# A change to a kernel

A Trainium2 kernel in raw Bass. Each change is traced through the code before it is run; then its result is given, and at the end why.

## The inputs

From the reference program:

~~~python
kernel_name = 'mk_adaln_d1_jaxref_r8_ed8d82'
~~~

The reference program's inputs, by name, type and shape:

~~~text
L0_attn_x: float32 [1, 1024, 256]
L0_attn_Wq: float32 [256, 256]
L0_attn_bq: float32 [256]
L0_attn_Wk: float32 [256, 256]
L0_attn_bk: float32 [256]
L0_attn_Wv: float32 [256, 256]
L0_attn_bv: float32 [256]
L0_attn_Wo: float32 [256, 256]
L0_attn_bo: float32 [256]
L0_attn_slopes: float32 [16]
L0_ffn_router_w: float32 [16, 256]
L0_ffn_expert_bias: float32 [16]
L0_ffn_gate_proj: float32 [16, 256, 224]
L0_ffn_up_proj: float32 [16, 256, 224]
L0_ffn_down_proj: float32 [16, 224, 256]
L0_c: float32 [1, 256]
L0_wmod: float32 [256, 1536]
~~~

## The kernel

This version passes the check below. Parts that the changes do not touch are left out, as marked.

~~~python
from contextlib import ExitStack
import numpy as np
import concourse.bass as bass
from concourse import mybir
F32 = mybir.dt.float32
BF16 = mybir.dt.bfloat16
U32 = mybir.dt.uint32
I32 = mybir.dt.int32
ALU = mybir.AluOpType
ACT = mybir.ActivationFunctionType
AX_X = mybir.AxisListType.X
P = 128
T = 1024
NT = T // P
E = 256
KE = E // P
H = 16
D = E // H
G = 4
QG = T // G
H_LOOP = 14
N_SUM = H_LOOP * NT
CH = 512
NCH = T // CH
TC = CH // P
NU = NCH * NT
LN_EPS = 1e-5
GATE_MIN = 0.25
HT = P // D
Q_PARTS = (0, 1, 0, 1, 2, 0)
K_PARTS = (0, 0, 1, 1, 0, 2)
R_MX = 4 * D
R_QK = 6 * D
# ... lines 34 to 38 left out
SLOTS = 2
# ... lines 40 to 42 left out
N_PROJ = {(-2, 1): 2, (-2, 2): 2, (-2, 3): 2, (-1, 0): 2}
NX = 16
TOPK = 4
INTER = 224
IH = INTER // 2
WARM_LOAD = 14
WARM_GATHER = 10
NTAB = 48
OWN_DVE = (0, 2, 4, 6)
# ... lines 52 to 57 stand in the diff
    i = np.arange(P)[:, None]
    dist = -np.abs(i - (np.arange(W_DIST)[None, :] - DIST0)).astype(np.float32)
    c = (np.arange(P) % NT)[:, None]
    j = np.arange(T)[None, :]
    same = (j // P) == c
    alibi_key = np.where(same, 0, -np.abs(j - P * c)).astype(np.float32)
    alibi_sign = np.sign(np.arange(NT)[None, :] - c).astype(np.float32)
    pick = np.zeros((P, G * (D + 1)), np.float32)
    for g in range(G):
        for d in range(D + 1):
            pick[32 * g + d, (D + 1) * g + d] = 1.0
    t = np.arange(T)
    rows = [((t // P) % TC == k) * 1.0 for k in range(TC)]
    qrows = np.stack(rows * 3 + [r * (t % P) for r in rows] * 3)
    return {
        "ident": np.eye(P, dtype=np.float32),
        "dist": dist,
        "alibi_key": alibi_key,
        "alibi_sign": alibi_sign,
# ... lines 77 to 85 stand in the diff
def on_partitions(ap, n):
    return bass.AP(ap.tensor, ap.offset, [[0, n]] + [list(a) for a in ap.ap])
def adaln_block(nc, a, out):
    with ExitStack() as ctx:
        def sb(name, shape, dt=F32):
            return ctx.enter_context(nc.sbuf_tensor(name, shape, dt))
        def sem(name):
            return ctx.enter_context(nc.semaphore(name))
        def dram(name, shape, dt):
            return nc.dram_tensor(name, shape, dt, kind="Internal").ap()
        q_rows = dram("q_rows", [H, 6 * D, T], BF16)
        k_rows = dram("k_rows", [H, 6 * D, T], BF16)
        al_rows = dram("al_rows", [6, H * NT, T], BF16)
        os_rows = dram("os_rows", [H_LOOP, 2 * D, T], F32)
        inv_rows = dram("inv_rows", [H_LOOP, T], F32)
        xn_rows = dram("xn_rows", [T, E], F32)
        z_rows = dram("z_rows", [TOPK * T, E], F32)
        w_gu = sb("w_gu", [P, NX, KE, 2 * INTER])
        w_dn = sb("w_dn", [P, NX, 2, E])
        flat_gu = w_gu[:].rearrange("p x k n -> p (x k n)")
        flat_dn = w_dn[:].rearrange("p x k n -> p (x k n)")
        def carver(flat):
            used = [0]
            def carve(shape, dt=F32):
                n = int(np.prod(shape[1:])) * (1 if dt in (F32, U32, I32) else 2) // (1 if dt in (F32, U32, I32) else 4)
# ... lines 111 to 131 left out
        rw_raw = early([NX, E])
        x_sb = sb("x_sb", [P, NT, E])
        hT = sb("hT", [P, KE, T])
        wo_sb = sb("wo_sb", [P, KE, E])
        cond = sb("cond", [P, KE])
        cond_silu = sb("cond_silu", [P, KE])
        cond_bc = sb("cond_bc", [P, KE, P])
        modc = sb("modc", [P, 4, KE])
        gates = sb("gates", [P, 2, E])
        qk_bias = sb("qk_bias", [P, 2, KE])
        q_bias_s = sb("q_bias_s", [P, KE])
# ... lines 143 to 154 stand in the diff
        mv = sb("mv", [P, NT, 2])
        std = sb("std", [P, NT])
        rstd = sb("rstd", [P, NT])
        al_sign = sb("al_sign", [P, NT])
        sign_part = sb("sign_part", [P, 3, NT], BF16)
        v_all = sb("v_all", [P, NT, E])
        q_st = sb("q_st", [P, SLOTS, T], BF16)
        k_st = sb("k_st", [P, NCH, SLOTS, T], BF16)
        qx = sb("qx", [P, 2, T], BF16)
        kx = sb("kx", [P, 2, CH], BF16)
        v_st = sb("v_st", [P, 2, NT, 32])
        bias_t = sb("bias_t", [P, 2, W_DIST])
# ... lines 167 to 171 left out
        probs = sb("probs", [P, 4, T])
        o_sb = sb("o_sb", [P, 2, QG])
        rsum = sb("rsum", [P, 2, G])
        attn_l = sb("attn_l", [P, 2, G, 2 * D])
        sum_c = sb("sum_c", [N_SUM, P])
        attT = sb("attT", [P, KE, T])
        inv = hT
        al_rest = attT[:, 0, :]
        xn = v_all
# ... lines 181 to 193 stand in the diff
        over = late([P, NX, NT])
        n_tiles = late([P, NX])
        ends = late([P, NX])
        starts = late([P, NX])
        pos = late([P, NT, TOPK])
# ... lines 199 to 209 stand in the diff
        exp_i = late([1, NTAB], I32)
        late = carver(probs[:].rearrange("p s n -> p (s n)"))
        xg = late([P, 4, E])
        xT = late([P, 2, KE, P])
        silu = late([P, 2, INTER])
        hid = late([P, 2, INTER])
        hidT = late([P, 2, 2, P])
# ... lines 217 to 224 stand in the diff
        z_sb += [v_all[:, TC * n:TC * n + TC, :].rearrange("p t e -> p (t e)") for n in range(2)]
        z_sb = [z.rearrange("p (j e) -> p j e", j=TOPK) for z in z_sb]
        ps = ctx.enter_context(nc.psum_tensor("ps", [P, 8, CH], F32))
        pick = route[:, 0:G * (D + 1)]
        ps_max = [ps[:, 2 * b:2 * b + 2, :] for b in range(2)]
        ps_st = [ps[:, 4 + b, :] for b in range(3)]
        ps_o = ps[:, 7, 0:QG]
        ps_m = ps[0:NT, 7, QG:QG + P]
        ps_ot = ps[:, 0, 0:2 * G * (D + 1)].rearrange("p (b g d) -> p b g d", b=2, g=G)
        ps_turn = [ps[P - 2 * D:P, 4 + n, :] for n in range(2)]
# ... lines 235 to 254 left out
        act_evac = sem("act_evac")
# ... lines 256 to 289 left out
        pv_done = sem("pv_done")
# ... lines 291 to 308 left out
        w_done = sem("w_done")
        y1_ready = sem("y1_ready")
        x2_done = sem("x2_done")
        var2_done = sem("var2_done")
        stats_done = sem("stats_done")
        std2_done = sem("std2_done")
        rstd2_done = sem("rstd2_done")
        xn_done = [sem("xn_done0"), sem("xn_done1")]
        xn_stored = sem("xn_stored")
# ... lines 318 to 332 stand in the diff
        xgT_ready = sem("xgT_ready")
        xT_act = sem("xT_act")
        xT_dve = sem("xT_dve")
        gu_ready = sem("gu_ready")
        silu2_done = sem("silu2_done")
        hid_done = sem("hid_done")
        hidT_ready = sem("hidT_ready")
        hidT_evac = sem("hidT_evac")
        y_ready = sem("y_ready")
# ... lines 342 to 349 left out
        WQ, WK, MODA, XT, Q0, K0, WV, WO, MODB, GATE, V0, Q1, K1 = 0, 1, 2, 3, 7, 9, 11, 12, 13, 14, 15, 19, 21
        N_GROUPS = 23
        emptied_by = (["dve"] * 3 + ["act", "dve"] * 2 + ["act"] * 16)
        bank_of = [0, 1, 2, 3, 4, 5, 6, 7, 2, 3, 4, 5, 6, 2, 3, 4, 5, 6, 7, 4, 5, 6, 4]
        def count(group, engine):
            return sum(e == engine for e in emptied_by[:group + 1])
        def wait_emptied(eng, group):
            s = dve_evac if emptied_by[group] == "dve" else act_evac
# ... lines 358 to 362 left out
        def steps(step):
            for c in range(-2, H):
                step(c)
        def maxima(c, p):
            g, q = (c + 1, 6) if p == 0 else (c + 2, 2 * p - 2)
            return (g, q) if 0 <= g < H else None
        def own_unit(j):
            return NCH * j + j // TC
# ... lines 371 to 378 left out
        def store_term(eng, w, f, first, last, g):
            rows, part = ((q_rows, Q_PARTS[g]), (k_rows, K_PARTS[g]))[w]
            return eng.dma_start(rows[first:last, D * g:D * g + D, :],
                                 qk_part[D * first - P * f:D * last - P * f, w, f, part, :])
        @block.sync
        def _(sp):
# ... lines 385 to 388 left out
            sp.dma_start(ident[:], a["ident"]).then_inc(ident_in, 16)
# ... lines 390 to 400 left out
            sp.dma_start(q_st[R_QK:R_QK + R_AL], a["query_rows"].bitcast(BF16).unsqueeze(1).broadcast_to([R_AL, SLOTS, T])).then_inc(rows_in, 16)
            sp.dma_start(k_st[R_QK + R_AL:R_ALL].rearrange("p c s n -> p (c s) n"),
                         a["one_rows"].bitcast(BF16).unsqueeze(1).broadcast_to([R_M, NCH * SLOTS, T])).then_inc(rows_in, 16)
            def store_head(h, w):
                rows, p0 = (q_rows, k_rows)[w], D * h
                for k in range(2):
                    src = (qk_part[p0:p0 + D, 0, 0, 0:2, :] if w == 0 else
                           qk_part[p0:p0 + D, 1, 0, k:k + 1, :].broadcast_to([D, 2, T]))
                    sp.dma_start(rows[h, 2 * D * k:2 * D * k + 2 * D, :].rearrange("(g r) t -> r g t", g=2),
# ... lines 410 to 419 left out
            def load_st(h):
                s = h % SLOTS
                sp.dma_start(q_st[0:R_QK, s, :], q_rows[h]).then_inc(st_in[s], 16)
                for ch in range(NCH):
                    sp.dma_start(k_st[0:R_QK, ch, s, :], k_rows[h]).then_inc(st_in[s], 16)
            def load_al(h):
                s = h % SLOTS
                for ch in range(NCH):
                    sp.dma_start(k_st[R_QK:R_QK + R_AL, ch, s, :],
# ... lines 429 to 447 left out
            def store_o(h):
                sp.wait_ge(o_evac, h + 1)
                sp.dma_start(os_rows[h].rearrange("r (g n) -> g r n", g=G), o_sb[:, h % 2, :]).then_inc(o_stored[h % 2], 16)
            def place_rows(g):
                sp.wait_ge(m_done, g + 1)
                for r in range(R_M):
                    to = R_QK + R_AL + r
                    sp.dma_start(q_st[to:to + 1, g % SLOTS, :].rearrange("p (i x) -> p i x", i=NT),
                                 m_row[:, r, :]).then_inc(m_in, 16)
            def step(c):
                if c == H - 2:
                    store_o(c - 1)
                if 2 <= c + 1 < H:
# ... lines 461 to 469 left out
                if 0 <= c + 1 < H:
                    place_rows(c + 1)
                if 2 <= c + 3 < H:
                    if c == -1:
                        sp.wait_ge(qk_terms, 16 * 8)
                    if c + 3 == HT:
                        sp.wait_ge(qk_stored[2], 16 * 12)
                    sp.wait_ge(max_used, NT * c + 2 * NT)
                    load_max(c + 3)
                if c == -1:
# ... lines 480 to 485 stand in the diff
                             xn[:, TC * hf:TC * hf + TC, :]).then_inc(xn_stored, 16)
            for s in range(4):
                sp.wait_ge(scattered[s], 16 * len(range(s, MAX_TILES, 4)))
            for t in range(NT):
                sp.dma_start(z_sb[t], z_rows.rearrange("(j t p) e -> p t j e", p=P, j=TOPK)[:, t]).then_inc(z_in[t], 16)
            for t in range(NT):
                if t in SUM_DVE:
                    sp.wait_ge(acc_done, SUM_DVE.index(t) + 1)
# ... lines 494 to 498 left out
        def _(act):
# ... lines 500 to 513 left out
            for ch in range(NCH):
                g = XT + KE * ch
                act.wait_ge(pe_group, g + 1)
                act.activation(hT[:, 0, CH * ch:CH * ch + CH], ps[:, bank_of[g], :], ACT.Identity,
                               bias=modc[:, 0, 0:1], scale=modc[:, 1, 0:1]).then_inc(act_evac, 1)
            def evac_qk(n, g, w, f, ch):
# ... lines 520 to 523 left out
                act.activation(qk_f[:, n % 2], ps[:, bank_of[g], :], ACT.Identity, bias=bias,
                               scale=D ** -0.5 if w == 0 else 1.0).then_inc(act_evac, 1)
                act.wait_ge(act_evac, count(g, "act"))
                act.copy(qk_part[:, w, f, 0, CH * ch:CH * ch + CH], qk_f[:, n % 2]).then_inc(qk_first, 1)
            def second_part(n, w, f, ch):
                act.wait_ge(qk_rest, n + 1)
                act.copy(qk_part[:, w, f, 1, CH * ch:CH * ch + CH], qk_r[:, n % 2]).then_inc(qk_second, 1)
# ... lines 531 to 537 left out
            act.wait_ge(consts_in, 16 * 4)
            act.wait_ge(q_bias_done, 1)
            for n in range(4):
                evac_qk(n, Q0 + n, n // 2, 0, n % 2)
            for w in range(2, 4):
                act.wait_ge(pe_group, WV + w - 1)
                act.copy(wT[:, w].rearrange("p k f -> p (k f)"), ps[:, bank_of[WV + w - 2], :]).then_inc(act_evac, 1)
            act.wait_ge(dist_in, 16)
            act.wait_ge(slopes_in, 16)
# ... lines 547 to 553 stand in the diff
                act.wait_ge(pe_group, V0 + g + 1)
                act.copy(v_all[:, 2 * g:2 * g + 2, :].rearrange("p t e -> p (t e)"), ps[:, bank_of[V0 + g], :]).then_inc(act_evac, 1)
                act.wait_ge(qk_second, 4)
                for w in range(2):
                    store_term(act, w, 0, 2, HT, g).then_inc(qk_terms, 16)
            make_bias_t(1)
            call_table(ACT.Exp)
            for n in range(4, 8):
                evac_qk(n, Q1 + n - 4, (n - 4) // 2, 1, n % 2)
                if 4 < n < 7:
                    second_part(n - 1, (n - 5) // 2, 1, (n - 1) % 2)
            def part_rows(g):
# ... lines 566 to 568 left out
                act.copy(m_f[:], ps_m).then_inc(m_copied, 1)
# ... lines 570 to 572 left out
            def step(c):
                for u in range(NU):
                    j, ch = u // NCH, u % NCH
                    if c >= 0:
# ... lines 577 to 580 left out
                        if ch == 0 and 4 * c + (j - 4) // 2 + 1 > 0:
                            act.wait_ge(pv_done, 4 * c + (j - 4) // 2 + 1)
# ... lines 583 to 586 left out
                    if u == 3 and 1 <= c + 1 < H:
# ... lines 588 to 590 left out
            def evac_o(h):
                act.wait_ge(pv_done, 4 * h + 4)
                if h >= 2:
                    act.wait_ge(o_stored[h % 2], 16 * (h // 2))
                act.copy(o_sb[:, h % 2, :], ps_o).then_inc(o_evac, 1)
            steps(step)
            evac_o(H - 1)
            def root(hf):
                act.wait_ge(var2_done, hf + 1)
                act.activation(std[:, TC * hf:TC * hf + TC], std[:, TC * hf:TC * hf + TC], ACT.Sqrt).then_inc(std2_done, 1)
            call_table(ACT.Sqrt)
            act.wait_ge(turned, 1)
            act.copy(attT[P - 2 * D:P, 1, 0:CH], ps_turn[0]).then_inc(att_act, 1)
            root(0)
            act.wait_ge(rstd2_done, 1)
            for t in range(TC):
                act.activation(xn[:, t, :], x_sb[:, t, :], ACT.Identity, bias=shift2[:, t:t + 1],
                               scale=rstd[:, t:t + 1]).then_inc(xn_done[0], 1)
            root(1)
            for g in range(4):
                hf, k = g // KE, g % KE
# ... lines 612 to 617 stand in the diff
            call_table(ACT.Silu)
            def tile(i, c):
                k = 4 * i + c if isinstance(i, int) else None
                if k is None or k + 1 < MAX_TILES:
                    act.wait_ge(xgT_ready, at(i, c + 1) + 1)
                    if k is None or k + 1 >= 2:
                        act.wait_ge(gu_ready, at(i, c + 1) - 1)
                    act.activation(xT[:, (c + 1) % 2, 0, :], ps[:, 0, 0:P], ACT.Identity,
                                   bias=modc[:, 2, 0:1], scale=modc[:, 3, 0:1]).then_inc(xT_act, 1)
                if k is None or 0 <= k - 1 < MAX_TILES:
# ... lines 628 to 630 left out
                    act.copy(hidT[0:IH, (c - 1) % 2], ps[0:IH, 4 + (c - 1) % 2, 0:2 * P].rearrange("p (a n) -> p a n", a=2)).then_inc(hidT_evac, 1)
# ... lines 632 to 638 left out
            for t in SUM_POOL:
                act.wait_ge(z_in[t], 16)
                for j in range(TOPK):
# ... lines 642 to 644 left out
        def _(pool):
            pool.dma_start(al_sign[:], a["alibi_sign"]).then_inc(sign_in, 16)
            pool.dma_start(slope_hc[:], bass.AP(a["slopes"].tensor, a["slopes"].offset, [[1, H], [0, NT], [1, 1]])).then_inc(sign_in, 16)
            pool.dma_start(slopes[:], on_partitions(a["slopes"], P)).then_inc(slopes_in, 16)
            for n, b in enumerate(("bq", "bk")):
                pool.dma_start(qk_bias[:, n, :], a[b].rearrange("(k p) -> p k", p=P), allow_slow_non_contiguous=True).then_inc(consts_in, 16)
            pool.dma_start(v_bias[:], on_partitions(a["bv"], P)).then_inc(consts_in, 16)
            pool.dma_start(o_bias[:], on_partitions(a["bo"], P)).then_inc(consts_in, 16)
            pool.dma_start(x_bias[:], on_partitions(a["expert_bias"], P)).then_inc(late_in, 16)
            pool.dma_start(triangle[:].rearrange("p a b -> p (a b)"), a["triangle"].bitcast(BF16)).then_inc(late_in, 16)
            pool.dma_start(route[:], a["route"]).then_inc(late_in, 16)
            pool.memset(v_st[:], 0.0).then_inc(v_init, 1)
            pool.wait_ge(v_init, 1)
            pool.memset(v_st[:, :, :, D:2 * D], 1.0).then_inc(v_init, 1)
# ... lines 659 to 666 left out
            def stage_v(h):
                if h >= 2:
                    pool.wait_ge(pv_done, 4 * h - 4)
                pool.tensor_copy(v_st[:, h % 2, :, 0:D], v_all[:, :, D * h:D * h + D]).then_inc(v_staged, 1)
            chain = [0]
            def link(ins):
                chain[0] += 1
                ins.then_inc(pool_chain, 1)
                pool.wait_ge(pool_chain, chain[0])
# ... lines 676 to 698 left out
            for g in range(4):
                pool.wait_ge(act_evac, count(V0 + g, "act"))
                last = pool.tensor_tensor(v_all[:, 2 * g:2 * g + 2, :], v_all[:, 2 * g:2 * g + 2, :],
                                          v_bias[:].unsqueeze(1).broadcast_to([P, 2, E]), ALU.add)
# ... lines 703 to 720 left out
            pool.tensor_scalar(modc[:, 3, :], modc[:, 3, :], 1.0, None, ALU.add).then_inc(raw_mod, 1)
            def gate_signs():
                pool.wait_ge(act_evac, count(GATE, "act"))
                link(pool.tensor_scalar(gsign[:], gates[:], 0.0, 2.0, ALU.is_ge, ALU.mult))
                link(pool.tensor_scalar(gsign[:], gsign[:], -1.0, None, ALU.add))
# ... lines 726 to 728 left out
            def gate_output():
                link(pool.tensor_tensor(gates[:], gabs[:], gsign[:], ALU.mult))
                pool.wait_ge(act_evac, count(WO, "act"))
                pool.tensor_tensor(wo_sb[:], wT[:, 3], gates[:, 0:1, :].broadcast_to([P, KE, E]), ALU.mult).then_inc(wo_done, 1)
            def add_o_bias():
                link(pool.tensor_tensor(o_bias[:], o_bias[:], gates[:, 0, :], ALU.mult))
                pool.wait_ge(xh_done, NT)
                pool.tensor_tensor(x_sb[:], x_sb[:], o_bias[:].unsqueeze(1).broadcast_to([P, NT, E]), ALU.add).then_inc(xg_done, 1)
# ... lines 737 to 742 left out
            def join_heads():
                for s in range(2):
                    pool.wait_ge(o_stored[s], 16 * H_LOOP // 2)
                half = P // D
                pool.dma_start(sum_c[:], os_rows[:, D, :].rearrange("h (a n) -> h a n", n=P)).then_inc(sums_in, 16)
                pool.dma_start(attT[:, 0, :], os_rows[0:half, 0:D, :]).then_inc(att_in, 16)
                pool.dma_start(attT[0:D * (H_LOOP - half), 1, :], os_rows[half:H_LOOP, 0:D, :]).then_inc(att_in, 16)
# ... lines 750 to 752 left out
                for k, (first, last) in enumerate(((0, half), (half, H_LOOP))):
                    pool.dma_start(inv[0:(last - first) * D, k, :],
                                   inv_rows[first:last].unsqueeze(1).broadcast_to([last - first, D, T])).then_inc(att_in, 16)
            def step(c):
                if 1 <= c and c + 1 < H:
                    stage_v(c + 1)
                if 0 <= c and c + 3 < H:
                    make_bias_d(c + 3)
                if 1 <= c + 1 < H:
                    split_rows(c + 1)
                if 0 <= c and c + 3 < H:
                    make_bias_p(c + 3)
                if 0 <= c < 3:
                    pool.wait_ge(qk_split, 8)
                    for w in range(2):
                        for g in (2 * c, 2 * c + 1):
                            store_term(pool, w, 1, HT, H, g).then_inc(qk_stored[2], 16)
# ... lines 770 to 786 left out
                if c == H - 2:
# ... lines 788 to 790 left out
            def first_expert(c):
                return max(0, min(c, H - 3) - C_EXP) + max(0, c - H + 3) * 3
            steps(step)
            load_expert(H - 1)
# ... lines 795 to 802 left out
            def scatter(n):
                pool.wait_ge(y_evac, n + 1)
                pool.indirect_dma_start(z_rows, bass.IndirectOffsetOnAxis(ap=tab_i[:, n, 1:2].bitcast(U32), axis=0),
                                        y_sb[:, n % 4, :], None, bounds_check=TOPK * T - 1,
# ... lines 807 to 816 left out
            for n, t in enumerate(SUM_POOL):
                for j in range(TOPK):
                    pool.wait_ge(z_scaled, TOPK * n + j + 1)
                    ins = pool.tensor_tensor(x_sb[:, t, :], x_sb[:, t, :], z_sb[t][:, j, :], ALU.add)
                    if j < TOPK - 1:
# ... lines 822 to 824 left out
        def _(dve):
# ... lines 826 to 828 left out
            def link(ins):
                chain[0] += 1
                ins.then_inc(dve_chain, 1)
                dve.wait_ge(dve_chain, chain[0])
# ... lines 833 to 840 left out
            dve.tensor_scalar(std[:], mv[:, :, 1], LN_EPS, None, ALU.add).then_inc(var_done, 1)
# ... lines 842 to 846 left out
            for w in range(2):
                dve.wait_ge(pe_group, WQ + w + 1)
                dve.tensor_copy(wT[:, w].rearrange("p k f -> p (k f)"), ps[:, bank_of[WQ + w], :]).then_inc(dve_evac, 1)
# ... lines 850 to 855 left out
            dve.tensor_copy(al_part[:, 3:6, :].rearrange("p g (j n) -> p g j n", n=P),
                            sign_part[:].unsqueeze(3).broadcast_to([P, 3, NT, P])).then_inc(sign_done, 1)
            dve.wait_ge(pe_group, MODA + 1)
            dve.tensor_copy(modc[:, 0:2, :].rearrange("p m k -> p (m k)"), ps[:, bank_of[MODA], 0:2 * KE]).then_inc(dve_evac, 1)
            dve.wait_ge(dve_evac, MODA + 1)
            dve.tensor_scalar(modc[:, 1, :], modc[:, 1, :], 1.0, None, ALU.add).then_inc(mod_done, 1)
            dve.wait_ge(mod_done, 1)
            for ch in range(NCH):
                g = XT + KE * ch + 1
                dve.wait_ge(pe_group, g + 1)
                dve.tensor_scalar(hT[:, 1, CH * ch:CH * ch + CH], ps[:, bank_of[g], :], modc[:, 1, 1:2], modc[:, 0, 1:2],
                                  ALU.mult, ALU.add).then_inc(dve_evac, 1)
            dve.tensor_copy(cond_bc[:], cond_silu[:].unsqueeze(2).broadcast_to([P, KE, P])).then_inc(bc_done, 1)
            dve.wait_ge(consts_in, 16 * 4)
            dve.tensor_scalar(q_bias_s[:], qk_bias[:, 0, :], D ** -0.5, None, ALU.mult).then_inc(q_bias_done, 1)
# ... lines 871 to 879 left out
            def step(c):
                for p in range(NT // 2):
# ... lines 882 to 888 left out
                    if c == H - 2 and p == 3:
                        invert_sums()
                    if c == H - 1 and p == 2:
                        normalise_last(H - 2)
                    if c == H - 1 and p == 3:
                        dve.wait_ge(att_in, 16 * 4)
                        normalise(slice(0, P), 0)
                        normalise(slice(0, P - 2 * D), 1)
            def row_max(g, q):
# ... lines 898 to 905 left out
                dve.tensor_tensor_reduce(
                    junk[:, n % 2, :], ps_max[n % 2].rearrange("p b n -> p (b n)"), bias_t[:, g % 2, off:off + T], 1.0, -3.0e38,
                    ALU.add, ALU.max, mx[:, g % 2, q:q + 1]).then_inc(max_used, 1)
            def own_tile(c, j):
# ... lines 910 to 914 left out
                dve.tensor_tensor(bank[:, t * P:t * P + P], bank[:, t * P:t * P + P], bias_d[:, c % D_SLOTS, :],
                                  ALU.add).then_inc(own_done, 1)
# ... lines 917 to 919 left out
            def normalise_last(h):
                dve.wait_ge(ot_ready, h - H_LOOP + 1)
                link(dve.reciprocal(rsum[:], ps_ot[:, :, :, D]))
                n = D * (h - H_LOOP)
                dve.tensor_tensor(attn_l[:, :, :, n:n + D], ps_ot[:, :, :, 0:D],
                                  rsum[:].unsqueeze(3).broadcast_to([P, 2, G, D]), ALU.mult).then_inc(att_last, 1)
# ... lines 926 to 928 left out
            normalise_last(H - 1)
            dve.wait_ge(turned, 2)
            dve.tensor_copy(attT[P - 2 * D:P, 1, CH:T], ps_turn[1]).then_inc(att_dve, 1)
            dve.wait_ge(xg_done, 1)
            def residual(t):
                dve.wait_ge(y1_ready, t + 1)
                dve.tensor_tensor(x_sb[:, t, :], ps[:, y1_banks[t % 4], 0:E], x_sb[:, t, :], ALU.add).then_inc(x2_done, 1)
                dve.wait_ge(x2_done, t + 1)
                dve.bn_stats(stats[:, t, :], x_sb[:, t, :]).then_inc(stats_done, 1)
            def variance(hf):
                dve.wait_ge(stats_done, TC * hf + TC)
                for n in range(TC * hf, TC * hf + TC):
                    last = dve.bn_aggr(mv[:, n, :], stats[:, n, :])
                link(last)
                dve.tensor_scalar(std[:, TC * hf:TC * hf + TC], mv[:, TC * hf:TC * hf + TC, 1], LN_EPS, None,
                                  ALU.add).then_inc(var2_done, 1)
# ... lines 945 to 954 left out
            residual(7)
            variance(1)
            dve.wait_ge(std2_done, 2)
            link(dve.reciprocal(rstd[:, TC:NT], std[:, TC:NT]))
            for t in range(TC, NT):
                dve.tensor_scalar(xn[:, t, :], x_sb[:, t, :], mv[:, t, 0:1], rstd[:, t:t + 1],
                                  ALU.subtract, ALU.mult).then_inc(xn_done[1], 1)
            col = [G * (D + 1)]
# ... lines 963 to 974 stand in the diff
                link(last)
                for t in range(TC * hf, TC * hf + TC):
                    last = dve.max_index(top8_i[:, t, :], top8[:, t, :], logits[:, t, :])
                link(last)
                r = slice(TC * hf, TC * hf + TC)
# ... lines 980 to 987 stand in the diff
            link(dve.tensor_reduce(top_s, top_e, AX_X, ALU.add))
            link(dve.reciprocal(top_s, top_s))
            dve.tensor_tensor(top_w, top_e, top_s.unsqueeze(2).broadcast_to([P, NT, TOPK]), ALU.mult).then_inc(w_top_done, 1)
            dve.wait_ge(before_ready, 1)
            counts = ps[:, 3, 0:NX]
            link(dve.tensor_tensor(over, counts.unsqueeze(2).broadcast_to([P, NX, NT]),
                                   c_sizes.unsqueeze(1).broadcast_to([P, NX, NT]), ALU.is_gt))
            link(dve.tensor_reduce(n_tiles, over, AX_X, ALU.add))
            dve.memset(starts, 1.0)
            link(dve.tensor_copy(before, ps[:, 2, 0:P].rearrange("p (t x) -> p t x", t=NT)))
# ... lines 998 to 1027 stand in the diff
            dve.wait_ge(tab_parts, 1)
            link(dve.scalar_tensor_tensor(out=tab_f, in0=ps[:, 4, NTAB:2 * NTAB], scalar=float(P), in1=tab_f,
# ... lines 1030 to 1035 stand in the diff
                    dve.wait_ge(xgT_ready, at(i, c + 1) + 1)
                    if k is None or k + 1 >= 2:
                        dve.wait_ge(gu_ready, at(i, c + 1) - 1)
                    dve.tensor_scalar(xT[:, (c + 1) % 2, 1, :], ps[:, 1, 0:P], modc[:, 3, 1:2], modc[:, 2, 1:2],
                                      ALU.mult, ALU.add).then_inc(xT_dve, 1)
                if k is None or 0 <= k < MAX_TILES:
                    dve.wait_ge(silu2_done, at(i, c) + 1)
                    if k is None or k >= 2:
                        dve.wait_ge(hidT_ready, at(i, c) - 1)
# ... lines 1045 to 1053 left out
            for t in SUM_DVE:
                dve.wait_ge(z_in[t], 16)
                for j in range(TOPK):
                    ins = dve.scalar_tensor_tensor(out=x_sb[:, t, :], in0=z_sb[t][:, j, :], scalar=top_w[:, t, j:j + 1],
                                                   in1=x_sb[:, t, :], op0=ALU.mult, op1=ALU.add)
                    if j < TOPK - 1:
# ... lines 1060 to 1062 left out
        def _(pe):
            def group(g):
                b = bank_of[g]
                if b in bank_of[:g]:
                    wait_emptied(pe, max(n for n in range(g) if bank_of[n] == b))
                return ps[:, b, :]
            def transpose_w(w, g):
                pe.wait_ge(w_in[w], 16)
                b = group(g)
                for k in range(KE):
                    for f in range(KE):
                        last = pe.transpose(b[:, k * E + f * P:k * E + f * P + P],
                                            w_raw[:, w, f, k * P:k * P + P], ident[:])
# ... lines 1076 to 1083 left out
            def project_t(g, w, f, ch, k):
                b = group(g) if k == 0 else ps[:, bank_of[g], :]
                ins = pe.matmul(b, wT[:, w, k, f * P:f * P + P], hT[:, k, CH * ch:CH * ch + CH],
# ... lines 1087 to 1089 left out
            def later_group(n):
                if n == 0:
                    pe.wait_ge(wmod_in[1], 16)
                    b = group(MODB)
                    modulations(b, 3, 2)
                    pe.wait_ge(router_in, 16)
                    for k in range(KE):
                        last = pe.transpose(b[:, 32 + k * NX:32 + k * NX + NX], rw_raw[:, k * P:k * P + P], ident[0:NX, 0:NX])
# ... lines 1098 to 1106 left out
                else:
                    pe.wait_ge(act_evac, count(WV, "act"))
                    b = group(V0 + n - 2)
                    for half in range(2):
                        t = 2 * (n - 2) + half
                        for k in range(KE):
                            last = pe.matmul(b[:, half * E:half * E + E], hT[:, k, t * P:t * P + P], wT[:, 2, k, :],
# ... lines 1114 to 1119 left out
            keep_warm(WARM_LOAD, bank_of[Q0])
# ... lines 1121 to 1126 left out
            for n in range(4):
# ... lines 1128 to 1130 left out
                for t in range(TC):
                    last = pe.transpose(b[:, t * P:t * P + P], xh[:, TC * ch + t, k * P:k * P + P], ident[:])
                last.then_inc(pe_group, 1)
            for g0, w in ((Q0, 0), (K0, 1)):
                for ch in range(NCH):
                    pe.wait_ge(act_evac, count(XT + KE * ch, "act"))
# ... lines 1137 to 1144 left out
            def project_rest(count):
                for s in range(projected[0], projected[0] + count):
                    n, k = s // KE, s % KE
                    project_t(Q1 + n, n // NCH, 1, n % NCH, k)
                projected[0] += count
            def step(c):
                if c == 0:
                    pe.wait_ge(act_evac, count(N_GROUPS - 1, "act"))
                    pe.wait_ge(rows_in, 16 * 2)
                    pe.wait_ge(late_in, 16 * 3)
                for p in range(NT // 2):
# ... lines 1156 to 1159 left out
                    if p == 1 and 0 <= c + 1 < H:
# ... lines 1161 to 1173 left out
                    if c == H - 1 and p == 1:
                        merge_o(H - 2)
            def scores(g, q):
                n, s = NT * g + q, g % 2
                if n == 0:
                    pe.wait_ge(dve_evac, count(N_GROUPS - 1, "dve"))
                    pe.wait_ge(act_evac, count(GATE, "act"))
# ... lines 1181 to 1184 left out
                for r in range(2):
                    k = slice(R_MX * r, R_MX * r + R_MX)
                    last = pe.matmul(ps_max[n % 2][:, r, :], qx[k, s, q * P:q * P + P], kx[k, s, :], start=True, stop=True)
                last.then_inc(max_ready, 1)
            def scores_t(c, j, ch):
                s, u = c % SLOTS, NCH * j + ch
# ... lines 1191 to 1199 left out
                for g in range(G):
                    r = j * P + 32 * g
                    last = pe.matmul(ps_st[n % 3][32 * g:32 * g + 32, :], k_st[0:R_ALL, ch, s, r:r + 32],
                                     q_st[0:R_ALL, s, CH * ch:CH * ch + CH], start=True, stop=not own)
                if own:
                    t = j % TC
                    for g in range(G):
                        last = pe.matmul(ps_st[n % 3][32 * g:32 * g + 32, t * P:t * P + P], ident[:, 32 * g:32 * g + 32],
                                         bias_d[:, c % D_SLOTS, :], start=False, stop=True)
                last.then_inc(st_ready, 1)
            def sum_pv(c, pair):
                if pair == 0:
                    pe.wait_ge(v_staged, c + 1)
                    pe.wait_ge(m_copied, min(H, c + 2))
# ... lines 1214 to 1216 left out
                for j in (2 * pair, 2 * pair + 1):
                    for g in range(G):
                        last = pe.matmul(ps_o[32 * g:32 * g + 32], v_st[:, c % 2, j, :], probs[:, j % 4, QG * g:QG * g + QG],
                                         start=(j == 0), stop=(j == NT - 1))
                last.then_inc(pv_done, 1)
            def rows_t(g):
                pe.wait_ge(max_used, NT * g + NT)
                if g == 0:
                    pe.wait_ge(act_evac, count(V0 + 3, "act"))
                elif g >= 2:
                    pe.wait_ge(o_evac, g - 1)
                pe.transpose(ps_m, mx[:, g % 2, :], ident[:]).then_inc(mT_ready, 1)
            def merge_o(h):
                pe.wait_ge(o_evac, h + 1)
                if h == H - 1:
# ... lines 1232 to 1240 left out
            sum_pv(H - 1, 3)
# ... lines 1242 to 1245 left out
            merge_o(H - 1)
            pe.wait_ge(att_last, 2)
            for t in range(NT):
                g, b = t // 2, t % 2
                last = pe.matmul(ps_turn[t // TC][:, t % TC * P:t % TC * P + P], attn_l[:, b, g, :], ident[:],
                                 start=True, stop=True)
                if t % TC == TC - 1:
                    last.then_inc(turned, 1)
            pe.wait_ge(att_done, 2)
            for t in range(NT):
                if t == 0:
                    pe.wait_ge(att_act, 1)
                if t == TC:
                    pe.wait_ge(att_dve, 1)
                if t >= 4:
                    pe.wait_ge(x2_done, t - 3)
# ... lines 1262 to 1280 stand in the diff
                pe.matmul(ps[:, 2, n * NX:P], triangle[:, 1, :], flat_mask[:, 0:P - n * NX], start=(n == 1), stop=False,
                          skip_group_check=True)
            pe.matmul(ps[:, 2, 0:P], triangle[:, 0, :], flat_mask, start=False, stop=True, skip_group_check=True)
# ... lines 1284 to 1298 stand in the diff
            def tile(i, c):
                k = 4 * i + c if isinstance(i, int) else None
                if k is None or 0 <= k < MAX_TILES:
                    e = expert(i, c)
                if k is None or k + 1 < MAX_TILES:
                    s = (c + 1) % 4
                    pe.wait_ge(gathered[s], (i + (c + 1) // 4) * 16 + 16)
                    if k is None or k + 1 >= 1:
                        pe.wait_ge(xT_act, at(i, c + 1))
                        pe.wait_ge(xT_dve, at(i, c + 1))
                    for kk in range(KE):
                        last = pe.transpose(ps[:, kk, 0:P], xg[:, s, kk * P:kk * P + P], ident[:])
                    last.then_inc(xgT_ready, 1)
                if k is None or 0 <= k - 1 < MAX_TILES:
# ... lines 1313 to 1315 left out
                    for kk in range(2):
                        last = pe.transpose(ps[0:IH, 4 + (c - 1) % 2, kk * P:kk * P + P],
                                            hid[:, (c - 1) % 2, kk * IH:kk * IH + IH], ident[:])
# ... lines 1319 to 1345 left out
def kernel(**inputs):
# ... lines 1347 to 1349 left out
    arrays = {short: np.ascontiguousarray(inputs[name]) for short, name in _INPUTS.items()}
    arrays["x"] = arrays["x"].reshape(T, E)
# ... lines 1352 to 1357 left out
    return r.results[0]["out_0"].reshape(1, T, E)
~~~

## The check

Each version is built for the chip and then run in the instruction-level simulator with its race detector on. The run must end, and the outputs must be finite and agree with the reference within bounds. A version can fail by a data race, a semaphore race, a deadlock, NaN or inf, wrong values, a read of memory that it has not written, or a refusal by the build. The simulator fills memory that was never written with NaN and refuses most reads of bytes that still belong to an earlier tile. The race detector takes semaphore waits and drains, with what follows from them, as order. Queue order serves between TensorE's matmuls and transposes, except in the row-tile case below; on another engine it does not order a compute instruction's write after an earlier compute instruction's read, whatever the distance. It also counts as data races, when nothing orders them, two engines on one PSUM bank and 32-partition quadrant, reads included; two matmuls from different row tiles of one tiling mode into one bank and quadrant; and two Pool instructions in which different Q7 cores both read or both write the same 16 partitions, the cores being counted from each operand's start partition. A wait on an engine's compute instruction covers its earlier compute instructions. Most reads of SBUF or PSUM bytes last written under another tensor's name are refused, padding included.

## Change 1, to the kernel above

~~~diff
--- before.py
+++ after.py
@@ -52,6 +52,7 @@
 SUM_DVE = (0, 1, 3, 4, 6, 7)
 SUM_POOL = (2, 5)
 MAX_TILES = (T * TOPK + NX * (P - 1)) // P
+CODES = (NT * np.arange(TOPK)[None, :] + np.arange(NT)[:, None]).reshape(-1)
 def host_constants():
     def bf16_bits(a):
         return (np.ascontiguousarray(a, np.float32).view(np.uint32) >> 16).astype(np.uint16)
@@ -77,9 +78,10 @@
         "query_rows": bf16_bits(qrows),
         "one_rows": bf16_bits(-np.ones((R_M, T))),
         "triangle": bf16_bits(np.concatenate([np.triu(np.ones((P, P)), 1), np.ones((P, P))], 1)),
+        "lo_rep": bf16_bits(np.repeat(np.arange(P), NT * TOPK)),
+        "hi_rep": bf16_bits(np.concatenate([np.repeat(np.arange(NTAB), NT * TOPK), CODES])),
         "route": np.concatenate([pick] + [np.broadcast_to(r, (P, r.shape[-1])) for r in (
-            np.arange(NX), P * np.arange(NT), np.arange(NTAB), np.arange(P),
-            np.arange(1, P + 1)[:, None], (NT * np.arange(TOPK)[None, :] + np.arange(NT)[:, None]).reshape(-1))
+            np.arange(NX), P * np.arange(NT), np.arange(1, P + 1)[:, None])
             for r in [np.asarray(r).reshape(-1 if np.ndim(r) == 1 else P, *([] if np.ndim(r) == 1 else [-1]))]],
             1).astype(np.float32),
     }
@@ -143,12 +145,12 @@
         v_bias = sb("v_bias", [P, E])
         o_bias = sb("o_bias", [P, E])
         x_bias = sb("x_bias", [P, NX])
-        rwT = sb("rwT", [P, KE, NX])
+        rwT = sb("rwT", [P, KE, 2, NX])
         slopes = sb("slopes", [P, H])
         slope_hc = sb("slope_hc", [P, 1])
         ident = sb("ident", [P, P])
         triangle = sb("triangle", [P, 2, P], BF16)
-        route = sb("route", [P, G * (D + 1) + NX + NT + NTAB + P + 1 + NT * TOPK])
+        route = sb("route", [P, G * (D + 1) + NX + NT + 1])
         dist = sb("dist", [P, W_DIST])
         table_call = sb("table_call", [1, 8])
         stats = sb("stats", [P, NT, 6])
@@ -181,13 +183,15 @@
         late = carver(bias_t[:].rearrange("p s n -> p (s n)"))
         shift2 = late([P, TC])
         logits = late([P, NT, NX])
+        scores_x = late([P, NCH, P])
         top8 = late([P, NT, 8])
         top8_i = late([P, NT, 8], U32)
         top_i = late([P, NT, TOPK])
         top_w = late([P, NT, TOPK])
         top_e = late([P, NT, TOPK])
         top_s = late([P, NT])
-        hot = late([P, NT, TOPK, NX])
+        hot = late([P, NT, TOPK, NX], BF16)
+        pairs = late([P, NT, 2, NX], BF16)
         hot_a = late([P, NT, TOPK, NX])
         mask = late([P, NT, NX], BF16)
         before = late([P, NT, NX])
@@ -199,11 +203,10 @@
         pos_i = late([P, NT, TOPK], I32)
         lo_i = late([P, NT, TOPK], I32)
         hi_i = late([P, NT, TOPK], I32)
-        lo_f = late([P, NT, TOPK])
-        hi_f = late([P, NT, TOPK])
+        lo_b = late([P, NT, TOPK], BF16)
+        hi_b = late([P, NT, TOPK], BF16)
         tab_f = late([P, NTAB])
         tab_e = late([P, NTAB])
-        slots_b = late([P, P], BF16)
         tab_i = late([P, NTAB, 2], I32)
         ended = late([NTAB, NX])
         exp_f = late([NTAB, 1])
@@ -217,8 +220,10 @@
         y_sb = late([P, 4, E])
         tab_n = NT * TOPK
         late = carver(probs[:].rearrange("p s n -> p (s n)"))
-        hot_lo = late([P, tab_n, P], BF16)
-        hot_hi = late([P, 2, tab_n, NTAB], BF16)
+        hot_lo = late([P, P, tab_n], BF16)
+        hot_hi = late([P, 2, NTAB, tab_n], BF16)
+        lo_rep = k_st[:].rearrange("p c s n -> p (c s n)")
+        hi_rep = q_st[:].rearrange("p s n -> p (s n)")[:, 0:(NTAB + 1) * tab_n]
         z_sb = [k_st[:, s].rearrange("p s n -> p (s n)").bitcast(F32) for s in range(NCH)]
         z_sb += [v.rearrange("p s n -> p (s n)").bitcast(F32) for v in (q_st[:], qx[:])]
         z_sb += [hT[:, k, :] for k in range(KE)]
@@ -318,15 +323,19 @@
         xnT_ready = sem("xnT_ready")
         xnT_evac = sem("xnT_evac")
         logits_ready = sem("logits_ready")
+        lt_ready = sem("lt_ready")
+        lt_evac = [sem(f"lt_evac{n}") for n in range(NCH)]
         top_shift = sem("top_shift")
         top_exp = sem("top_exp")
         w_top_done = sem("w_top_done")
         mask_done = sem("mask_done")
         before_ready = sem("before_ready")
         hot_done = sem("hot_done")
+        rep_in = sem("rep_in")
         table_ready = sem("table_ready")
         exp_col = sem("exp_col")
         exp_row = sem("exp_row")
+        exp_known = sem("exp_known")
         tab_parts = sem("tab_parts")
         tab_done = sem("tab_done")
         gathered = [sem(f"gathered{s}") for s in range(4)]
@@ -480,6 +489,9 @@
                     sp.wait_ge(qk_split, 4)
                     store_terms(1, 2, HT, (4, 5))
             steps(step)
+            sp.wait_ge(pv_done, 4 * H)
+            sp.dma_start(lo_rep, on_partitions(a["lo_rep"].bitcast(BF16), P)).then_inc(rep_in, 16)
+            sp.dma_start(hi_rep, on_partitions(a["hi_rep"].bitcast(BF16), P)).then_inc(rep_in, 16)
             for hf in range(NCH):
                 sp.wait_ge(xn_done[hf], TC)
                 sp.dma_start(xn_rows.rearrange("(t p) e -> p t e", p=P)[:, TC * hf:TC * hf + TC, :],
@@ -547,7 +559,7 @@
             make_bias_t(0)
             act.wait_ge(pe_group, MODB + 1)
             act.copy(modc[:, 2:4, :].rearrange("p m k -> p (m k)"), ps[:, bank_of[MODB], 0:2 * KE]).then_inc(raw_mod, 1)
-            act.copy(rwT[:].rearrange("p k n -> p (k n)"), ps[:, bank_of[MODB], 32:32 + KE * NX]).then_inc(act_evac, 1)
+            act.copy(rwT[:], ps[:, bank_of[MODB], 32:32 + KE * NX].rearrange("p (k x) -> p k x", k=KE).unsqueeze(2).broadcast_to([P, KE, 2, NX])).then_inc(act_evac, 1)
             act.wait_ge(pe_group, GATE + 1)
             act.copy(gates[:].rearrange("p g e -> p (g e)"), ps[:, bank_of[GATE], :]).then_inc(act_evac, 1)
             for g in range(4):
@@ -612,6 +624,8 @@
                 act.wait_ge(xnT_ready, g + 1)
                 act.activation(hT[:, k, CH * hf:CH * hf + CH], ps[:, 4 + g, :], ACT.Identity,
                                bias=modc[:, 2, k:k + 1], scale=modc[:, 3, k:k + 1]).then_inc(xnT_evac, 1)
+            act.wait_ge(lt_ready, 2)
+            act.copy(scores_x[:, 1, :], ps[:, 1, 0:P]).then_inc(lt_evac[1], 1)
             call_table(ACT.Exp)
             act.wait_ge(top_shift, 1)
             act.activation(top_e, top_w, ACT.Exp).then_inc(top_exp, 1)
@@ -963,12 +977,14 @@
             def consts(n):
                 col[0] += n
                 return route[:, col[0] - n:col[0]]
-            c_experts, c_sizes, c_tiles, c_slots, c_token, c_code = (consts(n) for n in (NX, NT, NTAB, P, 1, NT * TOPK))
+            c_experts, c_sizes, c_token = (consts(n) for n in (NX, NT, 1))
+            dve.wait_ge(lt_ready, 1)
+            dve.tensor_copy(scores_x[:, 0, :], ps[:, 0, 0:P]).then_inc(lt_evac[0], 1)
             dve.wait_ge(late_in, 16 * 3)
             for hf in range(NCH):
                 dve.wait_ge(logits_ready, hf + 1)
                 link(dve.tensor_tensor(logits[:, TC * hf:TC * hf + TC, :],
-                                       ps[:, hf, 0:TC * NX].rearrange("p (t x) -> p t x", t=TC),
+                                       ps[:, hf, P:2 * P].rearrange("p (t x) -> p t x", t=TC)[:, :, 0:NX],
                                        x_bias[:].unsqueeze(1).broadcast_to([P, TC, NX]), ALU.add))
                 for t in range(TC * hf, TC * hf + TC):
                     last = dve.max(top8[:, t, :], logits[:, t, :])
@@ -980,8 +996,8 @@
                 link(dve.tensor_copy(top_i[:, r], top8_i[:, r, 0:TOPK]))
                 link(dve.tensor_tensor(hot[:, r], top_i[:, r].unsqueeze(3).broadcast_to([P, TC, TOPK, NX]),
                                        c_experts.unsqueeze(1).unsqueeze(1).broadcast_to([P, TC, TOPK, NX]), ALU.is_equal))
-                link(dve.tensor_reduce(before[:, r], hot[:, r].rearrange("p t j x -> p t x j"), AX_X, ALU.add))
-                dve.tensor_copy(mask[:, r], before[:, r]).then_inc(mask_done, 1)
+                link(dve.tensor_tensor(pairs[:, r], hot[:, r, 0:2], hot[:, r, 2:4], ALU.add))
+                dve.tensor_tensor(mask[:, r], pairs[:, r, 0], pairs[:, r, 1], ALU.add).then_inc(mask_done, 1)
             dve.tensor_tensor(top_w, top8[:, :, 0:TOPK], top8[:, :, 0:1].broadcast_to([P, NT, TOPK]),
                               ALU.subtract).then_inc(top_shift, 1)
             dve.wait_ge(top_exp, 1)
@@ -998,30 +1014,35 @@
             link(dve.tensor_tensor_scan(ends, starts, n_tiles, 0.0, ALU.mult, ALU.add))
             link(dve.tensor_tensor(starts, ends, n_tiles, ALU.subtract))
             link(dve.tensor_scalar(starts, starts, float(P), None, ALU.mult))
-            link(dve.tensor_scalar(ended, ends[0:NTAB], c_token[0:NTAB], None, ALU.is_lt))
-            link(dve.tensor_reduce(exp_f, ended, AX_X, ALU.add))
-            dve.tensor_scalar(exp_f, exp_f, float(NX - 1), None, ALU.min).then_inc(exp_col, 1)
             link(dve.tensor_tensor(before, before, starts.unsqueeze(1).broadcast_to([P, NT, NX]), ALU.add))
             link(dve.tensor_tensor(hot_a, hot, before.unsqueeze(2).broadcast_to([P, NT, TOPK, NX]), ALU.mult))
             link(dve.tensor_reduce(pos, hot_a, AX_X, ALU.add))
             link(dve.tensor_copy(pos_i, pos))
             dve.tensor_scalar(hi_i, pos_i, 7, None, ALU.logical_shift_right)
             link(dve.tensor_scalar(lo_i, pos_i, P - 1, None, ALU.bitwise_and))
-            dve.tensor_copy(hi_f, hi_i)
-            link(dve.tensor_copy(lo_f, lo_i))
-            link(dve.tensor_copy(slots_b, c_slots))
-            dve.tensor_tensor(hot_hi[:, 0], hi_f.rearrange("p t j -> p (t j)").unsqueeze(2).broadcast_to([P, tab_n, NTAB]),
-                              c_tiles.unsqueeze(1).broadcast_to([P, tab_n, NTAB]), ALU.is_equal).then_inc(hot_done, 1)
+            dve.tensor_copy(hi_b, hi_i)
+            link(dve.tensor_copy(lo_b, lo_i))
+            dve.wait_ge(rep_in, 32)
+            part = tab_n // 4
+            def low(n):
+                r = slice(part * n, part * n + part)
+                dve.tensor_tensor(hot_lo[:, :, r], lo_b.rearrange("p t j -> p (t j)")[:, r].unsqueeze(1).broadcast_to([P, P, part]),
+                                  lo_rep.rearrange("p (s n) -> p s n", n=tab_n)[:, :, r], ALU.is_equal).then_inc(hot_done, 1)
+            rep = hi_rep.rearrange("p (s n) -> p s n", n=tab_n)
+            dve.tensor_tensor(hot_hi[:, 0], hi_b.rearrange("p t j -> p (t j)").unsqueeze(1).broadcast_to([P, NTAB, tab_n]),
+                              rep[:, 0:NTAB], ALU.is_equal).then_inc(hot_done, 1)
+            low(0)
             dve.wait_ge(hot_done, 1)
-            dve.tensor_tensor(hot_hi[:, 1], hot_hi[:, 0], c_code.unsqueeze(2).broadcast_to([P, tab_n, NTAB]),
+            dve.tensor_tensor(hot_hi[:, 1], hot_hi[:, 0], rep[:, NTAB:NTAB + 1].broadcast_to([P, NTAB, tab_n]),
                               ALU.mult).then_inc(hot_done, 1)
-            dve.wait_ge(hot_done, 2)
+            low(1)
+            dve.wait_ge(hot_done, 3)
             dve.tensor_scalar(hot_hi[:, 0], hot_hi[:, 0], c_token, None, ALU.mult).then_inc(hot_done, 1)
-            for n in range(tab_n):
-                dve.tensor_scalar(hot_lo[:, n, :], slots_b, lo_f[:, n // TOPK, n % TOPK:n % TOPK + 1], None,
-                                  ALU.is_equal).then_inc(hot_done, 1)
-            dve.wait_ge(exp_row, 1)
-            dve.tensor_copy(exp_i, ps[0:1, 5, 0:NTAB])
+            low(2)
+            low(3)
+            link(dve.tensor_scalar(ended, ends[0:NTAB], c_token[0:NTAB], None, ALU.is_lt))
+            link(dve.tensor_reduce(exp_f, ended, AX_X, ALU.add))
+            dve.tensor_scalar(exp_f, exp_f, float(NX - 1), None, ALU.min).then_inc(exp_col, 1)
             dve.wait_ge(table_ready, 1)
             dve.tensor_copy(tab_f, ps[:, 4, 0:NTAB])
             dve.tensor_scalar(tab_e, ps[:, 4, 0:NTAB], 0.0, 2.0 * TOPK * T, ALU.is_equal, ALU.mult).then_inc(tab_parts, 1)
@@ -1030,6 +1051,8 @@
                                           op0=ALU.mult, op1=ALU.add))
             link(dve.scalar_tensor_tensor(out=tab_i[:, :, 1], in0=tab_f, scalar=-1.0, in1=tab_e, op0=ALU.add, op1=ALU.add))
             dve.tensor_scalar(tab_i[:, :, 0], tab_i[:, :, 1], T - 1, None, ALU.bitwise_and).then_inc(tab_done, 1)
+            dve.wait_ge(exp_row, 1)
+            dve.tensor_copy(exp_i, ps[0:1, 5, 0:NTAB]).then_inc(exp_known, 1)
             def tile(i, c):
                 k = 4 * i + c if isinstance(i, int) else None
                 if k is None or k + 1 < MAX_TILES:
@@ -1262,19 +1285,31 @@
                 if t >= 3:
                     project_o(t, 0)
                 project_o(t, 1).then_inc(y1_ready, 1)
-            for hf in range(NCH):
-                pe.wait_ge(xn_done[hf], TC)
+            def turn_xn(hf, k):
+                for t in range(TC):
+                    last = pe.transpose(ps[:, 4 + KE * hf + k, t * P:t * P + P], xn[:, TC * hf + t, k * P:k * P + P], ident[:])
+                last.then_inc(xnT_ready, 1)
+            def route_t(hf):
+                pe.wait_ge(xnT_evac, KE * hf + KE)
                 for k in range(KE):
                     for t in range(TC):
-                        last = pe.transpose(ps[:, 4 + KE * hf + k, t * P:t * P + P], xn[:, TC * hf + t, k * P:k * P + P], ident[:])
-                    last.then_inc(xnT_ready, 1)
-            for hf in range(NCH):
-                pe.wait_ge(xnT_evac, KE * hf + KE)
-                for t in range(TC):
-                    for k in range(KE):
-                        last = pe.matmul(ps[:, hf, t * NX:t * NX + NX], hT[:, k, (TC * hf + t) * P:(TC * hf + t) * P + P],
-                                         rwT[:, k, :], start=(k == 0), stop=(k == KE - 1))
-                last.then_inc(logits_ready, 1)
+                        last = pe.matmul(ps[32 * t:32 * t + 2 * NX, hf, 0:P], rwT[:, k].rearrange("p a x -> p (a x)"),
+                                         hT[:, k, (TC * hf + t) * P:(TC * hf + t) * P + P],
+                                         start=(k == 0), stop=(k == KE - 1))
+                last.then_inc(lt_ready, 1)
+            def turn_route(hf):
+                pe.wait_ge(lt_evac[hf], 1)
+                pe.transpose(ps[:, hf, P:2 * P], scores_x[:, hf, :], ident[:]).then_inc(logits_ready, 1)
+            pe.wait_ge(xn_done[0], TC)
+            for k in range(KE):
+                turn_xn(0, k)
+            route_t(0)
+            pe.wait_ge(xn_done[1], TC)
+            turn_xn(1, 0)
+            turn_route(0)
+            turn_xn(1, 1)
+            route_t(1)
+            turn_route(1)
             pe.wait_ge(mask_done, NCH)
             flat_mask = mask.rearrange("p t x -> p (t x)")
             for n in range(1, NT):
@@ -1284,15 +1319,17 @@
             for n in range(NT):
                 last = pe.matmul(ps[:, 3, 0:NX], triangle[:, 1, :], mask[:, n, :], start=(n == 0), stop=(n == NT - 1))
             last.then_inc(before_ready, 1)
+            for n in range(tab_n):
+                if n % (tab_n // 4) == 0:
+                    pe.wait_ge(hot_done, (5, 5, 6, 7)[n // (tab_n // 4)])
+                last = pe.matmul(ps[:, 4, 0:2 * NTAB], hot_lo[:, :, n], hot_hi[:, :, :, n], start=(n == 0),
+                                 stop=(n == tab_n - 1))
+            last.then_inc(table_ready, 1)
             pe.wait_ge(exp_col, 1)
             pe.transpose(ps[0:1, 5, 0:NTAB], exp_f, ident[0:NTAB, 0:NTAB]).then_inc(exp_row, 1)
-            for n in range(tab_n):
-                pe.wait_ge(hot_done, 4 + n)
-                last = pe.matmul(ps[:, 4, 0:2 * NTAB], hot_lo[:, n, :], hot_hi[:, :, n, :], start=(n == 0),
-                                 stop=(n == tab_n - 1))
-            last.then_inc(table_ready, 1)
             keep_warm(WARM_GATHER, 6)
             pe.wait_ge(tab_done, 1)
+            pe.wait_ge(exp_known, 1)
             pe.wait_ge(w_done, 16 * 3 * NX)
             def expert(i, c):
                 return pe.value_load(exp_i[0:1, bass.ds(at(i, c), 1)], min_val=0, max_val=NX - 1)
~~~

### Trace

1. Hunks in order.
- CODES, `lo_rep`, `hi_rep`: new host constants. `route` loses 48+128+32 columns.
- `rwT` doubles to `[P, KE, 2, NX]`.
- bias_t carve: `scores_x` and `pairs` added, `hot`, `lo_b`, `hi_b` become BF16, `slots_b` dropped.
- probs carve: `hot_lo` and `hot_hi` get n innermost. `lo_rep` lies over k_st and `hi_rep` over q_st.
- New semaphores: lt_ready, lt_evac[2], rep_in, exp_known.
- SP: two loads behind pv_done.
- ACT: broadcast rwT copy, and evacuation of bank 1 to scores_x.
- DVE: evacuation of bank 0, logits from columns P:2P, mask by adds, regrouped one-hots, expert row moved late.
- PE: transposed routing in banks 0/1, table in bank 4 before the exp transpose in bank 5.

2. Space. In 4-byte words, bias_t gains scores_x 256 and pairs 128, and loses hot 256, lo/hi 32 and slots 64: net +32 words, 128 bytes. The late total comes to about 2300 words; W_DIST is not printed. probs: hot_lo 128·32/2 = 2048 and hot_hi 2·48·32/2 = 1536, total 3584 of 4096. lo_rep needs 4096 bf16 and k_st has 2·2·1024 = 4096. hi_rep needs 49·32 = 1568 of 2048. Elsewhere rwT grows 128 bytes and route shrinks 832.

3. SP loads. Could they overwrite k_st or q_st while PE reads them? `sp.wait_ge(pv_done, 4 * H)` is met by sum_pv(H-1, 3), 64th, issued after every `scores_t`; TensorE matmuls complete in program order, so all those reads are over. PE in turn consumed the earlier loads. The dtype: `on_partitions` rebuilds an AP from `ap.tensor`, and the tensor handle carries the dtype, so the bitcast is kept and no cast DMA arises. DVE waits `rep_in, 32`, the full count of both. Later, z loads reuse k_st and q_st under the same tensor names; they follow scattered, y_evac and the table, hence DVE's reads.

4. route_t(0) now runs before `xn_done[1]`. Could bank 0 still hold a y1 tile that DVE's residual(7) reads? y1_banks is not printed. PE first passes `xnT_evac >= 2`. ACT's evacuations stand after `root(1)`, which waits `var2_done` 2; DVE produces that after residual(7) and variance(1). So every y1 read is finished whatever the banks are.

5. route_t outputs: t = 0 writes partitions 0..31, t = 3 writes 96..127, with 2·NX = 32 columns of weights, so all 128 partitions of the bank's first 128 columns are written and the transpose meets no unwritten bytes. Do four open groups disturb one another? The Trainium skill's PSUM page says a starting matmul clears bits in its bank over the quadrants it writes; each t is its own quadrant, so k = 1 accumulates properly. All have K = 128, so there is one row tile. The interleaving equals that of sum_pv in shape, without a group-check exception being needed there.

6. Evacuations. DVE reads bank 0 after lt_ready 1. PE's next writes are turn_xn(1,0) in bank 6, then `pe.wait_ge(lt_evac[0], 1)` before writing bank 0 again. ACT reads bank 1 after lt_ready 2; turn_route(1) waits lt_evac[1]. DVE reads bank 1 only after logits_ready 2, behind ACT's copy. The transpose gives token rows with columns (t, 32); `[:, :, 0:NX]` takes the first copy, so logits are the same sums.

7. Deadlock on this stretch? ACT waits xnT_ready 3 and 4; turn_xn(1,1) sits behind turn_route(0), which needs DVE's copy, which needs only lt_ready 1. ACT's lt_ready 2 needs xnT_evac 4, already issued by ACT. DVE's logits_ready 2 needs lt_evac[1], issued before the ACT Exp wait on top_shift. The chain runs out with no cycle.

8. rwT copy: input `[P,2,16]` broadcast to `[P,2,2,16]`, matching output; three free dims. PE's waits on later ACT xnT_evac cover it.

9. Masks. hot 0/1 is linked, pairs linked, mask = pairs 0 + pairs 1, then mask_done. `before` loses its early write; its printed next use is `link(dve.tensor_copy(before, ps[:, 2, ...` which writes it first. Small integers are exact in bf16.

10. One-hots. `hi_b` and `lo_b` copies precede a linked wait that covers both. Values: hi below 48, lo below 128, code at most 31, token 1..128; all exact in bf16. lo_rep element s·32+n is s, agreeing with the `(s n)` view; low(0) takes n 0..7, low(3) takes 24..31.

11. hot_done values: hi0 1, low(0) 2, hi1 3, low(1) 4, hi0·token 5, low(2) 6, low(3) 7. hi1 reads hi0 after wait 1; the in-place scale waits 3, past hi1's read. Can another increment meet wait 1 or 3 falsely? All come from DVE, a strict FIFO queue, so the first and third are those instructions. PE: n = 0 waits 5, n = 8 waits 5 (low(1) is 4), n = 16 waits 6, n = 24 waits 7. Each matches its slices. Operands step 32 elements along a partition, legal; rhs `[P,2,48]` gives 96 columns, fitting bank 4.

12. Moved expert row. exp_col is issued before DVE waits table_ready; PE waits exp_col after the table. DVE reads bank 5 after exp_row, then exp_known; PE waits that before value_load and before tile writes to bank 5. keep_warm is in bank 6. DVE's bank 4 reads do not meet PE's write in bank 5. Printed code shows only PE loading exp_i.

13. Overlay on probs: xg gathers use tab_i, which follows table_ready, so PE has finished with hot_lo. route columns: `consts` takes NX, NT, 1, equal to the new width.

14. Weighing: no printed line gives a fault. The riskiest new access is route_t(0) in bank 0 ahead of xn_done[1], closed by root(1)'s `act.wait_ge(var2_done, hf + 1)`. What is left is omitted lines, such as another reader of exp_i or rwT, and the size of bias_t. The forecast is a pass.

Verdict before the run: it passes the check (chance of passing: 87 in 100).

### Result

The version passed the check. It also gave the right result on a Trainium2 chip.

## Why change 1 passed

A near version failed with a data race:

~~~text
RaceCondition: Single-core race (core 0)
READ(bias_t) without proper synchronization with prior op WRITE(bias_t) which is DVE instruction #473, but this READ is only synchronized with DVE instructions through #472.
Prior Instruction I-2804 : DVE TensorCopy wait:S[exp_row]>=1 out=[dt.int32@bias_t_set+2253:[[3840, 1], [1, 48]]] in=[dt.float32@ps_set+2560:[[4096, 1], [1, 48]]] 
Current Instruction I-5973 :  PE TensorLoad out=[R[PE_tmp_load_bias_t_5972]] in=[dt.int32@bias_t_set+2253:[[3840, 1], [1, 1]]] 
~~~

From that version to this one:

~~~diff
--- before.py
+++ after.py
@@ -336,4 +336,5 @@
         exp_col = sem("exp_col")
         exp_row = sem("exp_row")
+        exp_known = sem("exp_known")
         tab_parts = sem("tab_parts")
         tab_done = sem("tab_done")
@@ -1052,5 +1053,5 @@
             dve.tensor_scalar(tab_i[:, :, 0], tab_i[:, :, 1], T - 1, None, ALU.bitwise_and).then_inc(tab_done, 1)
             dve.wait_ge(exp_row, 1)
-            dve.tensor_copy(exp_i, ps[0:1, 5, 0:NTAB])
+            dve.tensor_copy(exp_i, ps[0:1, 5, 0:NTAB]).then_inc(exp_known, 1)
             def tile(i, c):
                 k = 4 * i + c if isinstance(i, int) else None
@@ -1329,4 +1330,5 @@
             keep_warm(WARM_GATHER, 6)
             pe.wait_ge(tab_done, 1)
+            pe.wait_ge(exp_known, 1)
             pe.wait_ge(w_done, 16 * 3 * NX)
             def expert(i, c):
~~~

The easiest place to break was the late expert row. The old kernel ran `dve.tensor_copy(exp_i, ps[0:1, 5, 0:NTAB])` before the instruction that raises `tab_done`. PE's `pe.wait_ge(tab_done, 1)` therefore covered it, because a wait on an engine's compute instruction covers its earlier compute instructions (the check's rule).

The change moves that copy behind the `tab_done` instruction, so that wait no longer reaches it. PE then loads `exp_i` in `expert` through `pe.value_load`.

This version closes the gap with `.then_inc(exp_known, 1)` on the copy and `pe.wait_ge(exp_known, 1)` before `expert` can run.

The near version lacks exactly these lines and the semaphore's declaration. Its message names the pair: prior I-2804, the DVE TensorCopy that waited `exp_row` and wrote 48 int32 at offset 2253 of `bias_t_set`, and current I-5973, a PE TensorLoad at the same offset. PE was ordered only through DVE instruction #472, likely the `tab_done` producer, while the copy is #473.

The deciding rule is that engines synchronise only through semaphores (skill overview), and the message shows it applied. Whether PE would load stale expert numbers on a chip without the wait was not run.

The trace in hindsight. The forecast was right. Step 12 decided it: it follows the copy, `exp_known` and PE's wait before `value_load`. Step 14 names bank 0 in route_t(0) as the riskiest access instead; that risk is also closed, by `var2_done`, as step 4 shows. Recounted: hot_done runs 1 to 7 and PE waits 5, 5, 6, 7; the carve's net growth is 32 words. The message puts `exp_i` at 2253 with 48 elements, ending at 2301 of 3840 words, which settles the unprinted size of bias_t. Step 12's "Printed code shows only PE loading exp_i" could not speak for the left-out lines; the pass leaves no unordered reader in the simulated run.

To carry over. When a compute instruction's write is moved behind the instruction whose semaphore used to cover it, check every reader on another engine: it needs a wait on an increment carried by the moved write itself or by a later compute instruction of that engine, or an order that follows from other waits or drains.
